# A change to a kernel

A Trainium2 kernel in raw Bass. Each change is traced through the code before it is run; then its result is given, and at the end why.

## The inputs

The reference program's inputs, by name, type and shape:

~~~text
x: float32 [12500, 256]
src: int32 [200000]
dst: int32 [200000]
edge_weight: float32 [200000]
L0_gnn_W: float32 [256, 256]
L0_gnn_b: float32 [256]
L0_gnn_W1: float32 [256, 256]
L0_gnn_b1: float32 [256]
L0_gnn_W2: float32 [256, 256]
L0_gnn_b2: float32 [256]
L0_mix_w_qkv: float32 [256, 768]
L0_mix_b_qkv: float32 [768]
L0_mix_kln_g: float32 [32]
L0_mix_kln_b: float32 [32]
L0_mix_vln_g: float32 [32]
L0_mix_vln_b: float32 [32]
L0_mix_w1: float32 [256, 256]
L0_mix_b1: float32 [256]
L0_mix_w2: float32 [256, 256]
L0_mix_b2: float32 [256]
L0_ffn_gamma: float32 [256]
L0_ffn_beta: float32 [256]
L0_ffn_Wr: float32 [256, 8]
L0_ffn_br: float32 [8]
L0_ffn_W1: float32 [8, 256, 512]
L0_ffn_b1: float32 [8, 512]
L0_ffn_W2: float32 [8, 512, 256]
L0_ffn_b2: float32 [8, 256]
~~~

## The kernel

This version passes the check below. Parts that the changes do not touch are left out, as marked.

~~~python
from contextlib import ExitStack
import concourse.bass as bass
from concourse import mybir
P = 128
N_NODES, D, N_EDGES = 12500, 256, 200000
HEADS, HEADC = 8, 32
N_EXPERTS, HIDDEN = 8, 512
EPS = 1e-5
DC = D // P
HC = HIDDEN // P
BLOCKS = -(-N_NODES // P)
assert BLOCKS % 2 == 0
NODES = BLOCKS * P
# ... lines 14 to 16 left out
STEP_TILES = 16
STEPS = 104
TILES = STEPS * STEP_TILES
# ... lines 20 to 23 left out
DST_BITS = 14
SPARE = 6
assert ((1 << DST_BITS) - NODES) % (SPARE * P) == 0 and NODES < 1 << DST_BITS and SPARE * D <= TILES
GRANULE_BITS = 3
GRANULE = 1 << GRANULE_BITS
LOT = 28
# ... lines 30 to 46 left out
SIDE = LOT // SIDES
# ... lines 48 to 53 left out
TOP = 2
X_UNROLL = 4
PARTS = (70, 28)
assert sum(PARTS) == BLOCKS
PART_FROM = (0, PARTS[0])
LOGIT_BLOCKS = -(-BLOCKS * N_EXPERTS // D)
assert PARTS[0] >= 2 * LOGIT_BLOCKS and LOGIT_BLOCKS % 2 == 0
GROUPS = len(PARTS) * N_EXPERTS
FIRST_TILES = PARTS[0] * TOP + N_EXPERTS - 1
# ... lines 63 to 68 stand in the diff
DOWN = HC * D + D
PLACE_CHUNK = 14
assert all(n % PLACE_CHUNK == 0 for n in PARTS)
BACK = 7
TAIL = 4
BACK_CHUNKS, TAIL_CHUNKS = PARTS[0] // BACK, PARTS[1] // TAIL
assert BACK_CHUNKS * BACK == PARTS[0] and TAIL_CHUNKS * TAIL == PARTS[1] and BACK_CHUNKS % 2 == 0
F32, I32, BF16 = mybir.dt.float32, mybir.dt.int32, mybir.dt.bfloat16
# ... lines 77 to 79 left out
def start_after(eng, sem, count):
    if not isinstance(count, int) or count > 0:
        eng.wait_ge(sem, count)
class Shared:
    pass
def gps_layer(nc, A, out):
    with ExitStack() as whole:
# ... lines 87 to 97 left out
        k.sb = lambda name, shape, dt=F32, ctx=whole: ctx.enter_context(nc.sbuf_tensor(name, shape, dt))
        k.ps = lambda name, shape, ctx: ctx.enter_context(nc.psum_tensor(name, shape, F32))
        k.records, k.granules = [], []
        for r in range(2):
            records = nc.dram_tensor(f"records{r}", [P * TILES // GRANULE, 2 * GRANULE], F32).ap()
            k.granules.append(records)
            k.records.append(records.rearrange("g (r w) -> (g r) w", w=2))
        k.place_dram = nc.dram_tensor("place_dram", [2, LOTS, BLOCKS], BF16).ap()
        k.places_dram = nc.dram_tensor("places_dram", [STEPS, STEP_TILES], I32).ap()
        k.xn_dram = nc.dram_tensor("xn_dram", [NODES + AHEAD * P, D], F32).ap()
# ... lines 108 to 114 stand in the diff
        k.ident = k.sb("ident", [P, P])
        k.ones = k.sb("ones", [P, P])
        k.eps = k.sb("eps", [P, 1])
        k.arena = k.sb("arena", [P, 7 * DC * D])
        parts = iter(range(0, 7 * DC * D, DC * D))
        wide = lambda: k.arena[:, bass.ds(next(parts), DC * D)].rearrange("p (c n) -> p c n", c=DC)
        k.gcn_w = wide()
# ... lines 122 to 137 left out
        with ExitStack() as sums:
# ... lines 139 to 146 left out
            def naturals(eng, n, count):
                _, values = nc.values_load_multi_w_load_instructions(
# ... lines 149 to 170 left out
def sort_phases(k, ctx):
# ... lines 172 to 174 left out
    def lent(columns, dt=F32):
        s.taken += columns
        assert s.taken <= BLOCKS * D
        return room[:, s.taken - columns:s.taken].bitcast(dt)
    s.lent = lent
# ... lines 180 to 182 left out
    s.before = lent(LOT * P // 2, BF16).rearrange("p (c e) -> p c e", e=P)
# ... lines 184 to 200 left out
def setup(k, s):
    nc, A = k.nc, k.A
    with ExitStack() as ctx:
        sb = lambda name, shape, dt=F32: k.sb(name, shape, dt, ctx)
        lent = s.lent
# ... lines 206 to 208 left out
        zero = lent(TILES)
# ... lines 210 to 225 left out
        row_i = sb("row_i", [P, 1], I32)
        row = sb("row", [P, 1])
# ... lines 228 to 277 left out
        zero_made, zeroed = k.sem("zero_made"), k.sem("zeroed")
# ... lines 279 to 291 left out
        with nc.Block() as block:
            @block.sync
            def _(sp):
# ... lines 295 to 300 left out
                sp.wait_ge(zero_made, 1)
                for r in range(2):
                    for half in range(2):
# ... lines 304 to 309 stand in the diff
                sp.dma_start(k.xn_dram[NODES:, :].rearrange("(t p) d -> p t d", p=P), pad).then_inc(zeroed, 16)
                sp.wait_ge(rows_cast, 1)
                with nc.allow_non_contiguous_dma(reason="rows of 98 words, two for each lot"):
# ... lines 313 to 316 left out
                sp.wait_ge(places_ready, 1)
                sp.dma_start(k.places_dram, places_i[0:STEPS, :]).then_inc(places_out, 16)
                sp.wait_ge(places_out, 16)
# ... lines 320 to 326 stand in the diff
                    for to, b in ((gcn_b, A["gnn_b"]), (gcn_b1, A["gnn_b1"]), (k.mix_b1, A["mix_b1"])):
                        act.dma_start(to[:, :], col(b)).then_inc(small_in, 16)
                    act.dma_start(bqkv[:, :], A["b_qkv"].rearrange("(a n) -> a n", a=1)).then_inc(small_in, 16)
# ... lines 330 to 343 left out
                with act.Fori(0, LOTS // 4) as i:
                    for r in range(4):
                        act.wait_ge(hist_done, 4 * i + r + 1 + HIST_CREDIT)
                        act.activation(s.counts[0:CNT_ROWS, bass.ds(4 * i + r, 1), :],
                                       ps_cnt[r][0:CNT_ROWS, 0:BLOCKS].unsqueeze(1), ACT.Copy).then_inc(cnt_copied, 1)
                for w, to in enumerate((gcn_WT, k.wqT)):
                    act.wait_ge(wT_ready, w + 1)
                    act.activation(to[:, :, :], psW[:, :, 0:D], ACT.Copy).then_inc(wT_copied, 1)
                act.wait_ge(folded, 1)
                act.activation(k.gcn_w[:, :, :], psO[:, :].rearrange("p (c n) -> p c n", c=DC),
                               ACT.Copy).then_inc(fold_copied, 1)
                act.wait_ge(turned_done, 1)
                act.activation(place_rows[:, :, :],
                               ps_cnt[3][0:LOTS, 0:2 * P].rearrange("p (j b) -> p j b", j=2)[:, :, 0:BLOCKS],
                               ACT.Copy).then_inc(rows_cast, 1)
            @block.gpsimd
            def _(pool):
                pool.iota(iota_i[:, :], pattern=[[1, P]], base=0, channel_multiplier=0).then_inc(iota_made, 1)
                pool.iota(step_tile_i[:, :], pattern=[[1, STEP_TILES]], base=0,
                          channel_multiplier=STEP_TILES).then_inc(iota_made, 1)
                pool.iota(row_i[:, :], pattern=[[0, 1]], base=-2, channel_multiplier=1).then_inc(iota_made, 1)
                pool.iota(granule_i[:, :], pattern=[[1, GROUPS_OUT * P]], base=0, channel_multiplier=0).then_inc(iota_made, 1)
                pool.iota(granule_col_i[:, :], pattern=[[P, GROUPS_OUT]], base=NOWHERE // 2,
                          channel_multiplier=1).then_inc(iota_made, 1)
                pool.memset(zero, 0.0).then_inc(zero_made, 1)
# ... lines 369 to 375 left out
                pool.affine_select(out=k.ident[:, :], in_=k.ident[:, :], compare_op=ALU.not_equal, fill=1.0,
                                   base=0, pattern=[[-1, P]], channel_multiplier=1).then_inc(diag_made, 1)
                pool.affine_select(out=tri[:, :], in_=tri[:, :], compare_op=ALU.is_gt, fill=0.0,
                                   base=0, pattern=[[1, P]], channel_multiplier=-1).then_inc(diag_made, 1)
                pool.affine_select(out=k.valid[:, :], in_=k.valid[:, :], compare_op=ALU.is_ge, fill=0.0,
                                   base=N_NODES - 1, pattern=[[-P, BLOCKS]],
                                   channel_multiplier=-1).then_inc(diag_made, 1)
                pool.affine_select(out=differ[:, :], in_=differ[:, :], compare_op=ALU.not_equal, fill=1.0,
                                   base=0, pattern=[[-1, P]], channel_multiplier=1).then_inc(diag_made, 1)
                pool.wait_ge(diag_made, 4)
                pool.affine_select(out=differ[:, :], in_=differ[:, :], compare_op=ALU.not_equal, fill=-1.0,
                                   base=1, pattern=[[-1, P]], channel_multiplier=1).then_inc(diag_made, 1)
            @block.vector
            def _(dve):
# ... lines 390 to 410 left out
                dve.tensor_copy(row[:, :], row_i[:, :]).then_inc(const_cast, 1)
# ... lines 412 to 415 left out
                dve.tensor_scalar(is_block[:, :], row[:, :], float(BLOCKS - 2), None, ALU.is_lt).then_inc(const_cast, 1)
                dve.tensor_scalar(s.before[0:CNT_ROWS, :, :],
                                  k.iota_row[0:CNT_ROWS, 0:LOT].unsqueeze(2).to_broadcast([CNT_ROWS, LOT, P]),
                                  row[0:CNT_ROWS, :], None, ALU.is_gt).then_inc(const_cast, 1)
# ... lines 420 to 424 left out
                dve.tensor_scalar(tmp_i, src, P - 1, 14, ALU.bitwise_and, ALU.logical_shift_left).then_inc(piece_done, 1)
                dve.wait_ge(piece_done, 1)
                dve.tensor_copy(s.pieces[:, 0, :], tmp_i).then_inc(piece_done, 1)
                dve.tensor_scalar(block_i, dst, (P - 1) << 7, None, ALU.bitwise_and).then_inc(piece_done, 1)
                dve.wait_ge(piece_done, 3)
                dve.tensor_copy(s.pieces[:, 1, :], block_i).then_inc(piece_done, 1)
                dve.tensor_scalar(tmp_i, dst, P - 1, None, ALU.bitwise_and).then_inc(piece_done, 1)
# ... lines 432 to 442 left out
                dve.tensor_scalar(edges_i[:, :], upto[:, LOTS - 1:LOTS], float(P - 1), None, ALU.add).then_inc(offs, 1)
# ... lines 444 to 447 left out
                dve.tensor_scalar(odd_i[:, :], ahead_i[:, :], GRANULE - 1, None, ALU.bitwise_and).then_inc(offs, 1)
# ... lines 449 to 461 left out
                dve.tensor_scalar(run3_i[:, :], run_i[:, :], float(GRANULE - 1), None, ALU.add).then_inc(offs, 1)
# ... lines 463 to 610 left out
    ctx = ExitStack()
    with ctx:
        sb = lambda name, shape, dt=F32: k.sb(name, shape, dt, ctx)
# ... lines 614 to 627 left out
        lane2 = sb("sort_lane2", [P, LOT, 2], BF16)
# ... lines 629 to 821 left out
def degrees_rows_table(k):
    nc, A = k.nc, k.A
    TRIPS = TILES // P
    GROUP = P // 2
# ... lines 826 to 836 left out
    HIGH, LOW = P // 32, 32
    EW_PIECES = 3
    WIDE = EW_PIECES * HIGH
    HALF_BANK = GROUP // 2
    READY = [BLOCKS * P * j // TILES_USED for j in range(TRIPS)] + [BLOCKS]
    assert TRIPS * P == TILES and HALF_BANK * WIDE <= 512 and HEAD + 1 == LEAD and LEAD + 3 < NORMS <= GROUPS_T + LEAD
    assert all(READY[j + 1] <= NORM * (2 * j + 2 + LEAD) for j in range(TRIPS))
    with ExitStack() as ctx:
        sb = lambda name, shape, dt=F32: k.sb(name, shape, dt, ctx)
        lent = k.acc[:, BLOCKS - 2 * TRIPS:, :].rearrange("p (r g) w -> p r g w", r=2)
# ... lines 847 to 867 left out
        of_block = sb("rows_of_block", [P, 2, BLOCKS])
        at_high = sb("rows_at_high", [P, GROUP, HIGH], BF16)
        at_low = sb("rows_at_low", [P, 2, GROUP, LOW], BF16)
        weighted = sb("rows_weighted", [P, 2, GROUP, EW_PIECES, HIGH], BF16)
# ... lines 872 to 910 left out
        ready = lambda j: range(READY[j], READY[j + 1])
# ... lines 912 to 920 left out
        with nc.Block() as block:
# ... lines 922 to 1214 left out
            def _(pe):
# ... lines 1216 to 1235 left out
                for g in range(GROUPS_T + 2):
                    r = g % 2
                    if g < GROUPS_T:
# ... lines 1239 to 1241 left out
                        for t in range(GROUP):
                            at = t % HALF_BANK * WIDE
# ... lines 1244 to 1266 left out
def gather_and_mix(k):
# ... lines 1268 to 1276 left out
    SLOT = STEP_TILES // 2
    WIDE = P + 1
    with ExitStack() as ctx:
        sb = lambda name, shape, dt=F32: k.sb(name, shape, dt, ctx)
        idx = sb("idx", [P, 2, STEP_TILES], I32)
# ... lines 1282 to 1291 left out
        zeros = sb("zeros2", [P, 512])
# ... lines 1293 to 1325 left out
        two = lambda bank: bank.rearrange("p (c n) -> p c n", c=2)
# ... lines 1327 to 1329 left out
        xl = two(kv[:, :, :, :].rearrange("p u c n -> p (u c n)")[:, 0:2 * D])
        pair_xT = xn[:, :, :].rearrange("p (u h) d -> p u h d", u=2)
        both = range(2)
        got = [k.sem(f"row_in{t}") for t in range(STEP_TILES)]
# ... lines 1334 to 1337 left out
        rows_out, x1_out, consts_in = k.sem("rows_out"), k.sem("x1_out"), k.sem("consts_in")
# ... lines 1339 to 1341 left out
        (idx_done, loci_done, loc_done, ewt_done, gather_held) = (
            k.sem(name) for name in "idx_done loci_done loc_done ewt_done gather_held".split())
# ... lines 1344 to 1346 left out
        (mask_made, kv_step, kvT_done, B_done, B_copied, M_done, mix_ready) = (
            k.sem(name) for name in "mask_made kv_step kvT_done B_done B_copied M_done mix_ready".split())
# ... lines 1349 to 1354 left out
        by_node = lambda a: a.rearrange("(p t) d -> p t d", p=P)
# ... lines 1356 to 1384 left out
        with nc.Block() as block:
            @block.sync
            def _(sp):
# ... lines 1388 to 1393 left out
                with sp.Fori(0, FULL) as j:
                    for q in range(LOOKAHEAD):
                        m = LOOKAHEAD * j + q
                        sp.wait_ge(k_turned, m + 1)
                        sp.dma_start(xn[:, q:q + 1, :],
                                     by_block(k.xn_dram)[:, bass.ds(m + LOOKAHEAD, 1), :]).then_inc(in_xn[q], 16)
# ... lines 1400 to 1405 left out
                def load_turned(i, u):
                    sp.dma_start(pair_xT[:, u, :, :], by_node(k.xT_dram)[:, bass.ds(2 * i, 2), :]).then_inc(in_xT[u], 16)
                def load_skip(i, u):
                    sp.dma_start(skip[:, u, :, :], by_node(k.skip_dram)[:, bass.ds(2 * i, 2), :]).then_inc(in_skip[u], 16)
                def put_x1(i):
# ... lines 1411 to 1417 stand in the diff
                def serve(i, u, more):
                    if more:
                        sp.wait_ge(mix_hid, i + 1)
# ... lines 1421 to 1431 left out
                sp.wait_ge(rows_out, 16 * PAIRS)
                sp.wait_ge(x1_out, 16 * PAIRS)
            @block.gpsimd
            def _(pool):
# ... lines 1436 to 1440 left out
                def gather_step(n, h):
                    pool.wait_ge(idx_done, n + 1)
                    for t in range(STEP_TILES):
# ... lines 1444 to 1446 left out
                        pool.indirect_dma_start(
                            out=rows[:, t, :], out_offset=None, in_=k.table,
                            in_offset=bass.IndirectOffsetOnAxis(idx[:, h, t:t + 1], 0)).then_inc(got[t], 16)
# ... lines 1450 to 1455 left out
            def _(act):
# ... lines 1457 to 1466 left out
                def deviations(m):
                    act.wait_ge(k_ss, m + 1)
                    start_after(act, k_rs, m)
                    act.activation(sd[:, :], ss[:, :], ACT.Sqrt, bias=k.eps[:, :],
                                   scale=1.0 / HEADC).then_inc(k_sd, 1)
                def aggregated(n, i):
# ... lines 1473 to 1475 left out
                    for h in both:
                        act.activation(h7[:, h:h + 1, :], k.acc[:, bass.ds(2 * i + h, 1), :], ACT.Copy,
                                       scale=k.dinv[:, bass.ds(2 * i + h, 1)]).then_inc(h7_done, 1)
# ... lines 1479 to 1483 left out
                def transposed(i):
                    act.wait_ge(h7T_done, i + 1)
                    start_after(act, gcn_hid, i)
                    act.activation(h7T, ps_T, ACT.Copy).then_inc(h7T_copied, 1)
# ... lines 1488 to 1492 left out
                def deviation(i):
                    act.wait_ge(mv_done, 2 * i + 2)
                    start_after(act, rstd_done, i)
                    act.activation(std[:, :], mv[:, :, 1], ACT.Sqrt, bias=eps2[:, :], scale=1.0 + EPS).then_inc(std_done, 1)
# ... lines 1497 to 1536 left out
            def _(dve):
                dve.memset(eps2[:, :], EPS * EPS).then_inc(eps2_made, 1)
                dve.memset(zeros[:, :], 0.0).then_inc(kv_consts, 1)
                dve.memset(kv[:, :, :, P:], 1.0).then_inc(kv_consts, 1)
                def unpack(h, n):
                    now = k.recs[:, bass.ds(n * STEP_TILES, STEP_TILES), :]
                    dve.tensor_scalar(idx[:, h, :], now[:, :, 0], (1 << DST_BITS) - 1, None,
                                      ALU.bitwise_and).then_inc(idx_done, 1)
                    dve.tensor_scalar(loc_i[:, h, :], now[:, :, 0], DST_BITS, None,
                                      ALU.logical_shift_right).then_inc(loci_done, 1)
# ... lines 1547 to 1549 left out
                def make_pick(h, t):
                    made = dve.tensor_scalar(pick[:, h, t, :], k.iota_row[:, :], loc[:, h, t:t + 1], ewt[:, h, t:t + 1],
# ... lines 1552 to 1554 left out
                def places_of(n):
                    _, places = nc.values_load_multi_w_load_instructions(
# ... lines 1557 to 1661 left out
                def step(n, h, mode, base, q, turn):
# ... lines 1663 to 1670 left out
                    for t in range(STEP_TILES):
                        make_pick(1 - h, t)
                        half, at = t // SLOT, t % SLOT
# ... lines 1674 to 1699 left out
            def _(pe):
# ... lines 1701 to 1786 left out
                def turn_rows(i):
                    pe.wait_ge(xl_done, 2 * i + 2)
                    start_after(pe, lgb_done, i)
                    turn_pair(ps_f, xl).then_inc(f_done, 1)
# ... lines 1791 to 1812 left out
                def step(n, h, mode, base, q, turns):
# ... lines 1814 to 1817 left out
                    for t in range(STEP_TILES):
                        pe.wait_ge(got[t], 16 * (n + 1))
# ... lines 1820 to 1828 left out
                        half, at = t // SLOT, t % SLOT
# ... lines 1830 to 1846 left out
def route(k):
    nc = k.nc
    with ExitStack() as ctx:
        sb = lambda name, shape, dt=F32: k.sb(name, shape, dt, ctx)
# ... lines 1851 to 1858 left out
        free = k.acc[:, LOGIT_BLOCKS:PARTS[0], :].rearrange("p t d -> p (t d)")
        SLOT = 2 * TOP
        halves = range(len(PARTS))
        size = N_EXPERTS * TOP * BLOCKS
        keep, count = (k.arena[:, n * size:(n + 1) * size] for n in range(2))
        def of_part(t, f):
            begin = N_EXPERTS * TOP * PART_FROM[f]
# ... lines 1866 to 1872 left out
        base = sb("base4", [P, GROUPS])
# ... lines 1874 to 1877 left out
        tile_no_i = sb("tile_no_i", [P, X_TILES], I32)
        tile_no = sb("tile_no", [P, X_TILES], BF16)
        lane_no = sb("lane_no", [P, P], BF16)
        tile_of_i = sb("tile_of_i", [P, 2], I32)
        tile_of = sb("tile_of", [P, 2])
# ... lines 1883 to 1923 stand in the diff
        by_row = lambda f, j: of_part(hit, f).rearrange("p e (j b) -> p e j b", j=TOP)[:, :, j, :].rearrange("p e b -> p b e")
        by_group = lambda t, f: t[:, f * N_EXPERTS:(f + 1) * N_EXPERTS].unsqueeze(2).to_broadcast(
# ... lines 1926 to 1932 stand in the diff
            def _(sp):
                for e in range(N_EXPERTS):
# ... lines 1935 to 1939 left out
                        sp.dma_start(b1, k.A["b1"][e].rearrange("(c p) -> p c", p=P)).then_inc(k.weights_in, 16)
            @block.scalar
# ... lines 1942 to 1952 stand in the diff
                for f in halves:
                    pool.memset(of_part(keep, f)[:, :, 1:], 1.0).then_inc(made, 1)
# ... lines 1955 to 1966 stand in the diff
                pool.memset(powers[:, :, :], 0.0).then_inc(powers_made, 1)
                for u in range(X_UNROLL + 1):
                    pool.wait_ge(powers_made, 1 + 2 * u)
                    for h in range(2):
                        pool.affine_select(out=powers[:, h, :], in_=powers[:, h, :], compare_op=ALU.not_equal,
                                           fill=float(GROUPS ** u), base=P * h - u, pattern=[[-X_UNROLL, X_TRIPS]],
                                           channel_multiplier=1).then_inc(powers_made, 1)
            @block.vector
            def _(dve):
                steps = [0]
                def after_last(op):
                    op.then_inc(step, 1)
                    steps[0] += 1
                    dve.wait_ge(step, steps[0])
                after_last(dve.tensor_scalar(rev[:, :], k.iota_row[:, 0:N_EXPERTS], -1.0, float(N_EXPERTS), ALU.mult, ALU.add))
                rev_all = rev[:, :].unsqueeze(1).to_broadcast(shape)
                for j in range(TOP):
# ... lines 1984 to 1987 left out
                    for f in halves:
                        after_last(dve.tensor_tensor(by_row(f, j), of_half(rev_all, f), of_half(per_row(first[:, :]), f), ALU.is_equal))
                        if j + 1 < TOP:
                            after_last(dve.scalar_tensor_tensor(out=of_half(logits, f), in0=by_row(f, j), scalar=LOWEST,
                                                                in1=of_half(logits, f), op0=ALU.mult, op1=ALU.add))
                dve.tensor_tensor(gap[:, :], best[:, 1, :], best[:, 0, :], ALU.subtract).then_inc(gap_done, 1)
# ... lines 1994 to 2002 stand in the diff
                after_last(dve.tensor_scalar(den[:, :], e2[:, :], 1.0, None, ALU.add))
                after_last(dve.reciprocal(k.gate_w[:, 0, :], den[:, :]))
                after_last(dve.tensor_tensor(k.gate_w[:, 1, :], k.gate_w[:, 0, :], e2[:, :], ALU.mult))
# ... lines 2006 to 2008 left out
                after_last(dve.tensor_scalar(total_i[:, 0:E], early, float(P - 1), None, ALU.add))
                after_last(dve.tensor_tensor(total_i[:, E:], total_i[:, 0:E], late, ALU.add))
                after_last(dve.tensor_scalar(tiles_i[:, :], total_i[:, :], 7, None, ALU.arith_shift_right))
                after_last(dve.tensor_copy(tiles[:, :], tiles_i[:, :]))
# ... lines 2013 to 2019 stand in the diff
                for f in halves:
                    after_last(dve.scalar_tensor_tensor(out=base[:, f * E:(f + 1) * E], in0=tile_start[:, 0:E], scalar=float(P),
                                                        in1=ps_n[:, f * E:(f + 1) * E], op0=ALU.mult, op1=ALU.add))
                after_last(dve.tensor_tensor(base[:, E:], base[:, E:], early, ALU.add))
                after_last(dve.tensor_scalar(limit[:, :], tile_end[:, 0:E], float(P), None, ALU.mult))
                after_last(dve.scalar_tensor_tensor(out=beyond[:, :], in0=tile_start[:, E:], scalar=float(P), in1=limit[:, :],
# ... lines 2026 to 2030 left out
                after_last(dve.tensor_tensor(of_part(count, 1), of_part(count, 1), over, ALU.add))
                after_last(dve.tensor_tensor(count, count, hit[:, :], ALU.mult))
                for f in halves:
                    after_last(dve.tensor_reduce(place[:, TOP * PART_FROM[f]:TOP * (PART_FROM[f] + PARTS[f])],
                                                 of_part(count, f).rearrange("p e i -> p i e"), AX.X, ALU.add))
                pos = pos_i
# ... lines 2037 to 2085 stand in the diff
                pe.wait_ge(made, ALL_MADE)
                for f in halves:
                    last = of_part(count, f)[:, :, TOP * PARTS[f] - 1]
                    pe.matmul(ps_n[:, f * N_EXPERTS:(f + 1) * N_EXPERTS], tri[:, :], last, start=True, stop=True)
                    total = pe.matmul(ps_n[:, GROUPS + f * N_EXPERTS:GROUPS + (f + 1) * N_EXPERTS], k.ones[:, :], last,
# ... lines 2091 to 2115 stand in the diff
        sb = lambda name, shape, dt=F32: k.sb(name, shape, dt, ctx)
        spans = iter(range(0, k.arena.shape[1], D))
        def room(slots, columns):
            taken = [next(spans) for _ in range(slots * columns // D)]
# ... lines 2120 to 2123 left out
        Y_RING = 4
# ... lines 2125 to 2128 left out
        idx = sb("idx5", [P, X_UNROLL, 1], I32)
        spot = sb("spot5", [P, Y_RING, 1], I32)
        BACK_ROWS = 1 + TOP
        behind = 2 * BACK_ROWS * BACK
        back = k.acc[:, 0:behind, :].rearrange("p (h r b) d -> p h r b d", h=2, r=BACK_ROWS)
        TAILS = (PARTS[0] - behind) // (TOP * TAIL)
# ... lines 2135 to 2141 stand in the diff
        (idx_done, x_done, xT_copied, up_copied, down_copied, hid_done, gelu_done, down_done, y_done,
         held) = (
            k.sem("tile_" + name) for name in (
                "idx_done x_done xT_copied up_copied down_copied hid_done gelu_done down_done y_done "
                "held").split())
        got = [k.sem(f"xrow_in{u}") for u in range(X_UNROLL)]
        y_out = [k.sem(f"y_out{j}") for j in range(Y_RING)]
# ... lines 2149 to 2182 left out
        with nc.Block() as block:
            @block.sync
            def _(sp):
# ... lines 2186 to 2197 left out
                for j in range(Y_RING):
                    sp.wait_ge(y_out[j], 16 * STORED)
# ... lines 2200 to 2208 left out
                for j in range(Y_RING):
                    sp.wait_ge(y_out[j], 16 * X_TILES // Y_RING)
                for c in range(TAIL_CHUNKS):
                    if c >= TAILS:
                        sp.wait_ge(tail_added, TOP * TAIL * (c - TAILS + 1))
                    at = PARTS[0] + c * TAIL
                    for j in range(TOP):
                        sp.dma_start(tails[:, c % TAILS, j, :, :], y_v[j][:, at:at + TAIL, :]).then_inc(tail_in[c], 16)
                for h in range(2):
                    sp.wait_ge(back_out[h], 16 * BACK * (BACK_CHUNKS // 2))
            @block.gpsimd
            def _(pool):
                def gather(t, u):
# ... lines 2222 to 2229 stand in the diff
                    pool.wait_ge(spots_done, t + 1)
                    pool.wait_ge(y_done, t + 1)
                    pool.sem_inc(held, 1)
                    pool.indirect_dma_start(out=k.y_rows, out_offset=bass.IndirectOffsetOnAxis(spot[:, u, 0:1], 0),
                                            in_=y[:, u, :], in_offset=None, bounds_check=TOP * SLOT_ROWS - 1,
                                            oob_is_err=False).then_inc(y_out[u], 16)
                for u in range(X_UNROLL):
                    gather(u, u)
                gather(X_UNROLL, 0)
                trips(pool, body)
            @block.scalar
            def _(act):
                def transposed(t, slot):
                    act.wait_ge(x_done, t + 1)
                    start_after(act, hid_done, t - 1)
                    for c in range(DC):
                        act.activation(xT[:, slot, c * P:(c + 1) * P], ps_x[slot][:, c * P:(c + 1) * P], ACT.Identity,
                                       scale=k.gb[:, 0, c:c + 1], bias=k.gb[:, 1, c:c + 1]).then_inc(xT_copied, 1)
# ... lines 2248 to 2258 left out
                for c in range(TAIL_CHUNKS):
                    act.wait_ge(tail_added, TOP * TAIL * (c + 1))
                    for n in range(PARTS[0] + c * TAIL, PARTS[0] + (c + 1) * TAIL):
                        act.dma_start(out_v[:, bass.ds(k.natural(act, n), 1), :], k.acc[:, n:n + 1, :]).then_inc(tail_out, 16)
                act.wait_ge(tail_out, 16 * TAIL * TAIL_CHUNKS)
            @block.vector
            def _(dve):
                for u in range(X_UNROLL):
                    dve.tensor_copy(idx[:, u, :], ids[:, u, 0:1]).then_inc(idx_done, 1)
                dve.wait_ge(k.weights_in, 16 * N_WEIGHTS)
                def finish(t, u, uses):
# ... lines 2270 to 2273 left out
                    dve.tensor_copy(spot[:, u:u + 1, :], ids[:, bass.ds(t + X_UNROLL, 1), 1:2]).then_inc(spots_done, 1)
                def next_indices(t, u):
                    dve.wait_ge(x_done, t + 1)
                    dve.tensor_copy(idx[:, u:u + 1, :], ids[:, bass.ds(t + X_UNROLL, 1), 0:1]).then_inc(idx_done, 1)
                expert = [dve.snap(dve.value_load(k.expert_words[0:1, 0:1]) & (N_EXPERTS - 1))]
                dve.tensor_copy(up_now[:, 0:1, :], k.up_all[:, bass.ds(expert[0], 1), :]).then_inc(up_copied, 1)
                def body(t, u, i):
# ... lines 2281 to 2286 left out
                    dve.tensor_copy(down_now[:, slot:slot + 1, :], k.down_all[:, bass.ds(e[0], 1), :]).then_inc(down_copied, 1)
                    start_after(dve, gelu_done, HC * t)
                    dve.tensor_copy(up_now[:, 1 - slot:2 - slot, :], k.up_all[:, bass.ds(e[1], 1), :]).then_inc(up_copied, 1)
# ... lines 2290 to 2323 left out
            def _(pe):
                def turn(t, u, i):
                    pe.wait_ge(got[u], 16 * (i + 1))
# ... lines 2327 to 2363 left out
def kernel(**inputs):
# ... lines 2365 to 2367 left out
    def padded(a, n, fill):
# ... lines 2369 to 2386 left out
~~~

## The check

Each version is built for the chip and then run in the instruction-level simulator with its race detector on. The run must end, and the outputs must be finite and agree with the reference within bounds. A version can fail by a data race, a semaphore race, a deadlock, NaN or inf, wrong values, a read of memory that it has not written, or a refusal by the build. The simulator fills memory that was never written with NaN and refuses most reads of bytes that still belong to an earlier tile.

## Change 1, to the kernel above

~~~diff
--- before.py
+++ after.py
@@ -63,6 +63,10 @@
 SLOT_BITS = 14
 SLOT_ROWS = 1 << SLOT_BITS
 SKIPPED = 1 << 17
+ROW_STEP = 1 << 7
+FIRST_FIELD = 18
+assert P == ROW_STEP and FIRST_FIELD + BLOCKS <= ROW_STEP and P * ROW_STEP == SLOT_ROWS
+assert FIRST_FIELD % SPARE == 0 and (ROW_STEP - FIRST_FIELD - BLOCKS) % SPARE == 0
 X_TILES = -(-(BLOCKS * TOP + N_EXPERTS - 1) // X_UNROLL) * X_UNROLL
 X_TRIPS = X_TILES // X_UNROLL
 UP = DC * HIDDEN + HC
@@ -108,7 +112,7 @@
         k.table = nc.dram_tensor("table", [1 << DST_BITS, D], F32).ap()
         k.skip_dram = nc.dram_tensor("skip_dram", [NODES, D], F32).ap()
         k.xT_dram = nc.dram_tensor("xT_dram", [NODES, D], F32).ap()
-        k.ffn_rows = nc.dram_tensor("ffn_rows", [NODES, D], F32).ap()
+        k.ffn_rows = nc.dram_tensor("ffn_rows", [SLOT_ROWS, D], F32).ap()
         k.x1_rows = nc.dram_tensor("x1_rows", [NODES, D], F32).ap()
         k.y_rows = nc.dram_tensor("y_rows", [TOP * SLOT_ROWS, D], F32).ap()
         k.iota_row = k.sb("iota_row", [P, P])
@@ -304,6 +308,9 @@
                         sp.dma_start(k.records[r].rearrange("(p t) w -> p (t w)", p=P)[:, half * TILES:(half + 1) * TILES],
                                      zero).then_inc(zeroed, 16)
                 spare = zero[:, 0:SPARE * D].rearrange("p (t d) -> p t d", d=D)
+                padded = k.ffn_rows.rearrange("(p t) d -> p t d", p=P)
+                for at in (*range(0, FIRST_FIELD, SPARE), *range(FIRST_FIELD + BLOCKS, ROW_STEP, SPARE)):
+                    sp.dma_start(padded[:, at:at + SPARE, :], spare).then_inc(zeroed, 16)
                 for at in range(NODES, 1 << DST_BITS, SPARE * P):
                     sp.dma_start(k.table[at:at + SPARE * P, :].rearrange("(t p) d -> p t d", p=P), spare).then_inc(zeroed, 16)
                 pad = zero[:, 0:AHEAD * D].rearrange("p (t d) -> p t d", d=D)
@@ -320,7 +327,7 @@
                 sp.dma_start(k.places[:, :], k.places_dram.rearrange("(o b) t -> o (b t)", o=1)).then_inc(places_in, 16)
                 sp.wait_ge(places_in, 16)
                 sp.wait_ge(place_in, 16)
-                sp.wait_ge(zeroed, 80 + 16 * len(range(NODES, 1 << DST_BITS, SPARE * P)))
+                sp.wait_ge(zeroed, 160 + 16 * len(range(NODES, 1 << DST_BITS, SPARE * P)))
             @block.scalar
             def _(act):
                 with nc.allow_non_contiguous_dma(reason="columns of a few hundred words"):
@@ -1411,7 +1418,7 @@
                     sp.dma_start(by_node(k.x1_rows)[:, bass.ds(2 * i, 2), :], k.acc[:, bass.ds(2 * i, 2), :]).then_inc(x1_out, 16)
                 def put_rows(i):
                     sp.wait_ge(xl_done, 2 * i + 2)
-                    sp.dma_start(by_node(k.ffn_rows)[:, bass.ds(2 * i, 2), :], xl).then_inc(rows_out, 16)
+                    sp.dma_start(by_node(k.ffn_rows)[:, bass.ds(2 * i + FIRST_FIELD, 2), :], xl).then_inc(rows_out, 16)
                 for u in both:
                     load_turned(u, u)
                     load_skip(u, u)
@@ -1883,41 +1890,40 @@
         tile_e = sb("tile_e", [P, 2])
         begun = sb("begun4", [P, 2, GROUPS - 1])
         powers = sb("powers4", [P, 2, X_TRIPS])
-        row_i = sb("row4_i", [P, 1], I32)
-        row = sb("row4", [P, 1])
-        entry_i = sb("entry_i", [P, TOP * BLOCKS, 2], I32)
+        FEW = 7
+        code_i = sb("code4_i", [P, BLOCKS // FEW], I32)
+        code = sb("code4", [P, TOP, BLOCKS // FEW])
         pos_i = free[:, 0:TOP * BLOCKS].bitcast(I32)
-        used, second, joint, plain = (free[:, 256 * n:256 * n + X_TILES] for n in range(1, 5))
-        FEW = 7
+        joint = free[:, 256:256 + X_TILES]
+        word = joint.bitcast(I32)
+        of_block, of_choice, unused = (free[:, 256 * n:256 * n + X_TILES].bitcast(I32) for n in range(2, 5))
         SPANS = ((0, FIRST_TILES + FIRST_TILES % 2), (0, X_TILES))
         widest = max(end - start for start, end in SPANS)
         assert all((end - start) % 2 == 0 and end <= X_TILES <= 256 for start, end in SPANS) and all(n % FEW == 0 for n in PARTS)
-        CHUNKS_P = [(f, TOP * PART_FROM[f] + j * PARTS[f] + i) for f in halves for j in range(TOP)
-                    for i in range(0, PARTS[f], FEW)]
+        CHUNKS_P = [(f, TOP * PART_FROM[f] + j * PARTS[f] + i, j, (PART_FROM[f] + i) // FEW) for f in halves
+                    for j in range(TOP) for i in range(0, PARTS[f], FEW)]
         assert BLOCKS * TOP <= 256
         taken = [5 * 256]
         def lent(n):
             begin = taken[0]
             taken[0] += n // 2
             return free[:, begin:begin + n // 2].bitcast(BF16)
-        at_lane, at_lane_row, at_lane_entry = (
-            lent(2 * FEW * P).rearrange("p (m b l) -> p m b l", m=2, b=FEW) for _ in range(3))
+        at_lane, coded = (lent(2 * FEW * P).rearrange("p (m b l) -> p m b l", m=2, b=FEW) for _ in range(2))
         at_tile = lent(2 * FEW * widest).rearrange("p (m b l) -> p m b l", m=2, b=FEW)
-        zeros = lent(X_TILES)
-        entry2, lane2, tile2 = (lent(2 * TOP * BLOCKS).rearrange("p (n two) -> p n two", two=2) for _ in range(3))
+        zeros = lent(512)
+        lane2, tile2 = (lent(2 * TOP * BLOCKS).rearrange("p (n two) -> p n two", two=2) for _ in range(2))
         later = N_EXPERTS * TOP * PARTS[1]
         over = free[:, taken[0]:taken[0] + later].rearrange("p (e i) -> p e i", e=N_EXPERTS)
         assert taken[0] + later <= (PARTS[0] - LOGIT_BLOCKS) * D and len(PARTS) == 2
         ps_n = k.ps("ps4_n", [P, 512], ctx)
-        ps_row = k.ps("ps4_row", [P, 512], ctx)
-        ps_entry = k.ps("ps4_entry", [P, 512], ctx)
+        ps_code = [k.ps(f"ps4_code{c}", [P, 512], ctx) for c in range(-(-FEW // 2))]
         ps_word = k.ps("ps4_word", [P, 512], ctx)
-        of_row, of_entry = ps_row[:, 0:X_TILES], ps_entry[:, 0:X_TILES]
+        of_few = [ps_code[b // 2][:, b % 2 * 256:][:, 0:X_TILES] for b in range(FEW)]
         (step, gap_done, e2_done, tri_made, made, counted, prefix_done, routed, lane_made, tile_made, placed, powers_made,
-         all_placed, zeros_made, entry_weighted, row_weighted, ids_step, tile_counted, words_done, words_kept) = (
+         zeros_made, coded_done, ids_step, tile_counted, words_done, words_kept) = (
             k.sem("route_" + name) for name in (
                 "step gap_done e2_done tri_made made counted prefix_done routed lane_made tile_made placed powers_made "
-                "all_placed zeros_made entry_weighted row_weighted ids_step tile_counted words_done words_kept").split())
+                "zeros_made coded_done ids_step tile_counted words_done words_kept").split())
         shape = [P, BLOCKS, N_EXPERTS]
         per_row = lambda t: t.unsqueeze(2).to_broadcast(shape)
         of_half = lambda t, f: t[:, PART_FROM[f]:PART_FROM[f] + PARTS[f], :]
@@ -1926,7 +1932,8 @@
             [P, N_EXPERTS, TOP * PARTS[f]])
         logits = k.logits
         LOWEST = -3.0e38
-        ALL_MADE = 2 * len(PARTS) + 1 + 2 + TOP * len(PARTS) + 1
+        CODED = 4
+        ALL_MADE = 2 * len(PARTS) + 1 + 2 + 1
         twos = lambda a: a.rearrange("p (n two) -> p n two", two=2)
         with nc.Block() as block:
             @block.sync
@@ -1942,11 +1949,12 @@
             def _(act):
                 act.wait_ge(gap_done, 1)
                 act.activation(e2[:, :], gap[:, :], ACT.Exp).then_inc(e2_done, 1)
-                for n in range(len(CHUNKS_P)):
+                act.wait_ge(routed, CODED)
+                for n, (f, at, j, c) in enumerate(CHUNKS_P):
                     m = n % 2
                     act.wait_ge(lane_made, n + 1)
                     start_after(act, placed, n - 1)
-                    act.activation(at_lane_row[:, m, :, :], at_lane[:, m, :, :], ACT.Copy, scale=row[:, :]).then_inc(row_weighted, 1)
+                    act.activation(coded[:, m, :, :], at_lane[:, m, :, :], ACT.Copy, scale=code[:, j, c:c + 1]).then_inc(coded_done, 1)
             @block.gpsimd
             def _(pool):
                 pool.memset(tri[:, :], 1.0).then_inc(tri_made, 1)
@@ -1955,12 +1963,8 @@
                     pool.memset(of_part(keep, f)[:, :, 0:1], 0.0).then_inc(made, 1)
                 pool.iota(tile_no_i[:, :], pattern=[[1, X_TILES]], base=0, channel_multiplier=0).then_inc(made, 1)
                 pool.iota(tile_of_i[:, :], pattern=[[P, 2]], base=0, channel_multiplier=1).then_inc(made, 1)
-                pool.iota(row_i[:, :], pattern=[[0, 1]], base=1, channel_multiplier=1).then_inc(made, 1)
-                for f in halves:
-                    for j in range(TOP):
-                        begin = TOP * PART_FROM[f] + j * PARTS[f]
-                        pool.iota(entry_i[:, begin:begin + PARTS[f], :], pattern=[[1, PARTS[f]], [0, 2]],
-                                  base=PART_FROM[f] + j * BLOCKS, channel_multiplier=0).then_inc(made, 1)
+                pool.iota(code_i[:, :], pattern=[[FEW * ROW_STEP, BLOCKS // FEW]], base=FIRST_FIELD * ROW_STEP,
+                          channel_multiplier=1).then_inc(made, 1)
                 pool.wait_ge(tri_made, 1)
                 pool.affine_select(out=tri[:, :], in_=tri[:, :], compare_op=ALU.is_gt, fill=0.0,
                                    base=0, pattern=[[1, P]], channel_multiplier=-1).then_inc(made, 1)
@@ -1994,9 +1998,9 @@
                 dve.wait_ge(made, ALL_MADE)
                 dve.tensor_copy(tile_no[:, :], tile_no_i[:, :]).then_inc(routed, 1)
                 dve.tensor_copy(tile_of[:, :], tile_of_i[:, :]).then_inc(routed, 1)
-                dve.tensor_copy(row[:, :], row_i[:, :]).then_inc(routed, 1)
-                dve.tensor_copy(entry2[:, :, :], entry_i[:, :, :]).then_inc(routed, 1)
                 dve.tensor_copy(lane_no[:, :], k.iota_row[:, :]).then_inc(routed, 1)
+                after_last(dve.tensor_scalar(code[:, 0, :].bitcast(I32), code_i[:, :], 16, None, ALU.logical_shift_left))
+                dve.tensor_scalar(code[:, 1, :], code[:, 0, :], -1.0, None, ALU.mult).then_inc(routed, 1)
                 dve.memset(zeros[:, :], 0.0).then_inc(zeros_made, 1)
                 dve.tensor_tensor_scan(count, keep, hit[:, :], 0.0, ALU.mult, ALU.add).then_inc(counted, 1)
                 dve.wait_ge(e2_done, 1)
@@ -2013,7 +2017,7 @@
                 after_last(dve.tensor_tensor(tiles[:, E:], tiles[:, E:], tiles[:, 0:E], ALU.subtract))
                 after_last(dve.tensor_tensor_scan(tile_end[:, :], k.ones[:, 0:GROUPS], tiles[:, :], 0.0, ALU.mult, ALU.add))
                 after_last(dve.tensor_tensor(tile_start[:, :], tile_end[:, :], tiles[:, :], ALU.subtract))
-                dve.wait_ge(routed, 5)
+                dve.wait_ge(routed, 4)
                 for h in range(2):
                     dve.tensor_scalar(begun[:, h, :], tile_start[:, 1:], tile_of[:, h:h + 1], 0.0, ALU.is_le, ALU.add,
                                       accum_out=tile_e[:, h:h + 1]).then_inc(tile_counted, 1)
@@ -2037,49 +2041,47 @@
                 after_last(dve.tensor_scalar(pos, place, -1.0, None, ALU.add))
                 dve.tensor_scalar(lane_i, pos, P - 1, None, ALU.bitwise_and).then_inc(routed, 1)
                 dve.tensor_scalar(tile_i[:, :], pos, 7, None, ALU.logical_shift_right).then_inc(routed, 1)
-                dve.wait_ge(routed, 7)
+                dve.wait_ge(routed, 6)
                 in_two = lambda a: a.unsqueeze(2).to_broadcast([P, TOP * BLOCKS, 2])
                 dve.tensor_copy(lane2[:, :, :], in_two(lane_i)).then_inc(routed, 1)
                 dve.tensor_copy(tile2[:, :, :], in_two(tile_i[:, :])).then_inc(routed, 1)
-                dve.wait_ge(routed, 9)
-                for n, (f, at) in enumerate(CHUNKS_P):
+                dve.wait_ge(routed, 8)
+                for n, (f, at, j, c) in enumerate(CHUNKS_P):
                     m, (start, end) = n % 2, SPANS[f]
                     wide = [P, FEW, P // 2, 2]
                     narrow = [P, FEW, (end - start) // 2, 2]
                     by_lane = lambda t: t[:, m, :, :].rearrange("p b (l two) -> p b l two", two=2)
                     of_entries = lambda t, shape: t[:, at:at + FEW, :].unsqueeze(2).to_broadcast(shape)
-                    start_after(dve, row_weighted, n - 1)
+                    start_after(dve, coded_done, n - 1)
                     dve.tensor_tensor(by_lane(at_lane), twos(lane_no[:, :]).unsqueeze(1).to_broadcast(wide),
                                       of_entries(lane2, wide), ALU.is_equal).then_inc(lane_made, 1)
                     start_after(dve, placed, n - 1)
                     dve.tensor_tensor(at_tile[:, m, :, 0:end - start].rearrange("p b (l two) -> p b l two", two=2),
                                       twos(tile_no[:, start:end]).unsqueeze(1).to_broadcast(narrow),
                                       of_entries(tile2, narrow), ALU.is_equal).then_inc(tile_made, 1)
-                    dve.wait_ge(lane_made, n + 1)
-                    dve.tensor_tensor(by_lane(at_lane_entry), by_lane(at_lane), of_entries(entry2, wide),
-                                      ALU.mult).then_inc(entry_weighted, 1)
                 gather_id, scatter_id = k.ids[:, 0:X_TILES, 0], k.ids[:, X_UNROLL:, 1]
                 dve.memset(k.ids[:, X_TILES:, 0], 0).then_inc(routed, 1)
                 dve.memset(k.ids[:, 0:X_UNROLL, 1], 0).then_inc(routed, 1)
                 dve.wait_ge(words_done, 1)
                 dve.tensor_copy(k.expert_words[0:1, :], ps_word[0:1, 0:X_TRIPS]).then_inc(words_kept, 1)
-                dve.wait_ge(all_placed, 1)
-                dve.tensor_scalar(second, of_entry, float(BLOCKS), None, ALU.is_ge).then_inc(ids_step, 1)
-                dve.tensor_copy(plain, of_entry).then_inc(ids_step, 1)
-                dve.tensor_scalar(used, of_row, 0.5, float(SKIPPED), ALU.is_lt, ALU.mult).then_inc(ids_step, 1)
+                for b in range(FEW):
+                    dve.wait_ge(placed, len(CHUNKS_P))
+                    if b == 0:
+                        after_last(dve.tensor_copy(joint, of_few[b]))
+                    else:
+                        after_last(dve.scalar_tensor_tensor(out=joint, in0=of_few[b], scalar=float(1 << b), in1=joint,
+                                                            op0=ALU.mult, op1=ALU.add))
+                dve.tensor_scalar(gather_id, word, 16 - 7, (P - 1) * ROW_STEP, ALU.logical_shift_right, ALU.bitwise_and).then_inc(ids_step, 1)
+                dve.tensor_scalar(of_block, word, 23, ROW_STEP - 1, ALU.logical_shift_right, ALU.bitwise_and).then_inc(ids_step, 1)
+                dve.tensor_scalar(of_choice, word, 31 - SLOT_BITS, SLOT_ROWS, ALU.logical_shift_right,
+                                  ALU.bitwise_and).then_inc(ids_step, 1)
+                dve.tensor_scalar(unused, joint, 0.0, float(SKIPPED), ALU.is_equal, ALU.mult).then_inc(ids_step, 1)
                 dve.wait_ge(ids_step, 2)
-                dve.scalar_tensor_tensor(out=joint, in0=of_row, scalar=float(BLOCKS), in1=plain, op0=ALU.mult,
-                                         op1=ALU.add).then_inc(ids_step, 1)
+                dve.tensor_tensor(gather_id, gather_id, of_block, ALU.add).then_inc(ids_step, 1)
                 dve.wait_ge(ids_step, 4)
-                dve.scalar_tensor_tensor(out=plain, in0=second, scalar=-float(BLOCKS), in1=joint, op0=ALU.mult,
-                                         op1=ALU.add).then_inc(ids_step, 1)
-                dve.wait_ge(ids_step, 5)
-                dve.tensor_scalar(gather_id, plain, -float(BLOCKS), 0.0, ALU.add, ALU.max).then_inc(ids_step, 1)
-                dve.scalar_tensor_tensor(out=joint, in0=second, scalar=float(SLOT_ROWS), in1=plain, op0=ALU.mult,
-                                         op1=ALU.add).then_inc(ids_step, 1)
-                dve.wait_ge(ids_step, 7)
-                dve.scalar_tensor_tensor(out=scatter_id, in0=joint, scalar=-float(BLOCKS), in1=used, op0=ALU.add,
-                                         op1=ALU.add).then_inc(ids_step, 1)
+                dve.tensor_tensor(unused, unused, of_choice, ALU.add).then_inc(ids_step, 1)
+                dve.wait_ge(ids_step, 6)
+                dve.tensor_tensor(scatter_id, gather_id, unused, ALU.add).then_inc(ids_step, 1)
             @block.tensor
             def _(pe):
                 pe.wait_ge(counted, 1)
@@ -2091,25 +2093,21 @@
                                       start=True, stop=True)
                 total.then_inc(prefix_done, 1)
                 pe.wait_ge(zeros_made, 1)
-                for bank in (of_row, of_entry):
-                    pe.matmul(bank, zeros[:, 0:P], zeros[:, :], start=True, stop=False, skip_group_check=True)
+                for bank in ps_code:
+                    pe.matmul(bank[:, :], zeros[:, 0:P], zeros[:, :], start=True, stop=False, skip_group_check=True)
                 pe.wait_ge(tile_counted, 2)
                 pe.wait_ge(powers_made, 1 + 2 * (X_UNROLL + 1))
                 for h in range(2):
                     last = pe.matmul(ps_word[0:1, 0:X_TRIPS], tile_e[:, h:h + 1], powers[:, h, :], start=(h == 0), stop=(h == 1))
                 last.then_inc(words_done, 1)
-                for n, (f, at) in enumerate(CHUNKS_P):
+                for n, (f, at, j, c) in enumerate(CHUNKS_P):
                     m, (start, end) = n % 2, SPANS[f]
                     pe.wait_ge(tile_made, n + 1)
-                    for weighted, ready, bank in ((at_lane_row, row_weighted, of_row), (at_lane_entry, entry_weighted, of_entry)):
-                        pe.wait_ge(ready, n + 1)
-                        for b in range(FEW):
-                            last = pe.matmul(bank[:, start:end], weighted[:, m, b, :], at_tile[:, m, b, 0:end - start],
-                                             start=False, stop=False, skip_group_check=True)
+                    pe.wait_ge(coded_done, n + 1)
+                    for b in range(FEW):
+                        last = pe.matmul(of_few[b][:, start:end], coded[:, m, b, :], at_tile[:, m, b, 0:end - start],
+                                         start=False, stop=n + 1 == len(CHUNKS_P), skip_group_check=True)
                     last.then_inc(placed, 1)
-                for bank in (of_row, of_entry):
-                    last = pe.matmul(bank, zeros[:, 0:P], zeros[:, :], start=False, stop=True, skip_group_check=True)
-                last.then_inc(all_placed, 1)
 def experts(k):
     nc, A = k.nc, k.A
     with ExitStack() as ctx:
@@ -2135,7 +2133,8 @@
         tails = k.acc[:, behind:behind + TAILS * TOP * TAIL, :].rearrange("p (h r b) d -> p h r b d", h=TAILS, r=TOP)
         out_v = k.out.rearrange("(t p) d -> p t d", p=P)
         x1_v = k.x1_rows.rearrange("(p t) d -> p t d", p=P)
-        y_v = [k.y_rows[j * SLOT_ROWS:j * SLOT_ROWS + NODES, :].rearrange("(p t) d -> p t d", p=P) for j in range(TOP)]
+        y_v = [k.y_rows[j * SLOT_ROWS:(j + 1) * SLOT_ROWS, :].rearrange("(p t) d -> p t d", p=P)[:, FIRST_FIELD:FIRST_FIELD + BLOCKS, :]
+               for j in range(TOP)]
         ps_x = [k.ps(f"ps5_x{j}", [P, 512], ctx) for j in range(2)]
         ps_h = [k.ps(f"ps5_h{j}", [P, 512], ctx) for j in range(2)]
         ps_y = [k.ps(f"ps5_y{j}", [P, 512], ctx) for j in range(2)]
@@ -2222,8 +2221,7 @@
                     pool.wait_ge(idx_done, t + 1)
                     pool.sem_inc(held, 1)
                     pool.indirect_dma_start(out=xrow[:, u, :], out_offset=None, in_=k.ffn_rows,
-                                            in_offset=bass.IndirectOffsetOnAxis(idx[:, u, 0:1], 0),
-                                            bounds_check=NODES - 1, oob_is_err=False).then_inc(got[u], 16)
+                                            in_offset=bass.IndirectOffsetOnAxis(idx[:, u, 0:1], 0)).then_inc(got[u], 16)
                 def body(t, u, i):
                     if not (isinstance(t, int) and t + 1 + X_UNROLL >= X_TILES):
                         gather(t + 1 + X_UNROLL, (u + 1) % X_UNROLL)
~~~

### Trace

1. Hunks in order.
   - Constants: `ROW_STEP = 128`, `FIRST_FIELD = 18` and two asserts.
   - `k.ffn_rows` grows from `NODES` to `SLOT_ROWS` rows.
   - `setup`, SP: zero DMAs into the padding of `ffn_rows`; the `zeroed` wait goes from 80 to 160.
   - `put_rows`: block index shifted by `FIRST_FIELD`.
   - `route` buffers: `row*` and `entry_i` go; `code_i`, `code`, `coded`, `word`, `of_block`, `of_choice`, `unused` come; `zeros` is 512 wide; PSUM has four `ps_code` banks for two; `all_placed`, `entry_weighted`, `row_weighted` go, `coded_done` comes.
   - ACT: waits `routed` 4, then writes `coded` with scale `code[:, j, c:c+1]`.
   - Pool: one iota for `code_i`; `ALL_MADE` changes.
   - DVE: `code` built, `routed` waits renumbered, entry product removed, decode rewritten.
   - PE: seven half-bank accumulators; the closing zero matmuls go.
   - `experts`: `y_v` re-sliced; the gather's bounds check removed.

2. Constants. 12500 nodes give BLOCKS = 98. 18 + 98 = 116 ≤ 128, 128·128 = 16384 = `SLOT_ROWS`, 18 % 6 = 0, (128 − 116) % 6 = 0. All asserts hold, and `SPARE` is defined earlier.

3. Zeroing. `range(0, 18, 6)` gives 3 DMAs and `range(116, 128, 6)` gives 2. Each is [128, 6, 256] from `spare`, 1536 of the 1664 columns of `zero`, behind `zero_made`. Earlier there were 4 record DMAs plus the `xn_dram` pad, 5·16 = 80; five more make 160. The SP wait therefore needs every increment. Any other wait on `zeroed` would stand in lines left out.

4. Encoding. `code_i[p, c]` = (18 + 7c)·128 + p, at most 109·128 + 127 = 14079. Shifted left by 16 it is an fp32 with biased exponent 18 + 7c and top seven mantissa bits p; the low 16 bits are zero, so bf16 holds it exactly. Could it be subnormal or infinite? Exponents run from 18 to 115 after the scaling by 2^b, so neither. The shift runs in raw-bit mode on int32, which the Trainium skill describes as exact. `code[:, 1, :]` is the negation, read only after `after_last` has waited for the shift.

5. `made`: 4 keep memsets, 3 iotas, 1 affine_select make 8; `ALL_MADE` = 4 + 1 + 2 + 1 = 8. `code_i` is thus complete before DVE reads it.

6. `routed`: `tile_no` 1, `tile_of` 2, `lane_no` 3, negated code 4. ACT waits for `CODED` = 4. Can a later increment replace one of these? The next ones, for `lane_i` and `tile_i`, follow `dve.wait_ge(routed, 4)`, so no. Then 6, and after `lane2`/`tile2`, 8: the chain agrees. ACT sends `e2_done` before waiting for `routed`, and DVE reaches `routed` 4 before waiting for `e2_done`, so there is no cycle.

7. Chunk ring. `CHUNKS_P` has 2·(10 + 4) = 28 entries. n = 0, 1: `start_after` counts are −1 and 0, no wait. n = 2: DVE waits `coded_done` ≥ 1, so ACT has read `at_lane[0]`; `at_tile[0]` waits `placed` ≥ 1. ACT waits `lane_made` ≥ 3 and `placed` ≥ 1 before rewriting `coded[0]`. PE waits `tile_made` 3 and `coded_done` 3. At n = 27 the counts are 26, 26, 28, 28. The removed `lane_made` wait guarded only the entry product, which is gone too. With one producer per semaphore no count can be met by another source.

8. Indices. For f = 1, j = 1, i = 21: `at` = 140 + 28 + 21 = 189, c = 91 // 7 = 13, so b = 6 is entry 195, block 97, exponent 109 + 6 = 115. `code` has 14 columns, so c = 13 is in range. The sign carries j.

9. PSUM. `of_few[6]` is `ps_code[3][:, 0:204]`; `of_few[5]` is columns 256 to 459 of bank 2. X_TILES = 204. With `ps_n` and `ps_word` six banks are named here; whether outer ones live is not printed, though `experts` names six as well. Two accumulators share a bank: does one clear the other's bits? Only the zero matmul over all 512 columns has `start=True`; afterwards every matmul is `start=False`, so bits stay set and values add. `zeros` is now 512 bf16, matching the moving operand, and `zeros_made` guards it.

10. Closing. Do the missing final matmuls leave DVE reading early? `last` is b = 6 and increments `placed`; matmuls complete in program order by the Trainium skill, so `placed` 28 covers all seven accumulators. The last chunk spans 0:204 with `stop=True`. Nothing reads the columns past 204 of a half, and that skill says `last_mm` has no observable effect.

11. Joining. Each (lane, tile) receives at most one entry, so every sum is one value plus zeros. `joint = of_few[b]·2^b + joint` has one PSUM input, and `after_last` separates the in-place steps. Signed zeros from 0·(−code): even if −0 survived, `is_equal` 0.0 yields SKIPPED, and 131072 + 16384 is still beyond 32767.

12. Decode. word >> 9 & 0x3F80 gives p·128; word >> 23 & 127 gives 18 + block; word >> 17 & 0x4000 gives choice·16384. An unused slot has gather id 0: row 0, is it written? It is p = 0, t = 0, zeroed in step 3. `ids_step`: 2 precedes the block add, 4 precedes the `unused` add, 6 precedes the last add. Adds stay below 2^24, exact in fp32. `word` and `joint` are the same bytes, written before.

13. Space. `joint` to `unused` occupy 256 to 1280 and lending starts at 1280, so no overlap. Lent columns are 1792 + 1428 + 256 + 392, less than before; SBUF names shrink too.

14. `put_rows` writes p·128 + 18 + t, which the gather id names. The largest id is 127·128 + 115 = 16371 < 16384, so the dropped bounds check loses nothing. `y_v[j]` reads j·16384 + p·128 + 18 + t, where scatter ids point. Entries of `y_rows` beyond blocks 18 to 115 are never read.

15. Weighing. No fault was found in the printed lines. The riskiest new access is the gather of `ffn_rows` row 0 by unused lanes, closed by `sp.dma_start(padded[:, at:at + SPARE, :], spare)`. The remaining doubt lies in the PSUM columns past 204, outer PSUM use and left-out lines. The forecast is that the version passes.

Verdict before the run: it passes the check (chance of passing: 86 in 100).

### Result

The version passed the check. It also gave the right result on a Trainium2 chip.

## Why change 1 passed

A near version failed with a data race:

~~~text
RaceCondition: Single-core race (core 0)
WRITE(y_rows) without proper synchronization with prior op WRITE(y_rows) that updates y_out0 to 816, but this WRITE only waited on y_out0 >= 800 since its last clear or decrement (1856 increments before that are not counted). Both are SDMA packets (numbered per (queue, engine) ring, over the whole run, in the order their producers registered them): prior is packets on SWDGE queue 0 (qPoolDynamic) engines 7,8,9,10,11,12,13,14,15 (#2348 on engine 0); current is packets on SWDGE queue 0 (qPoolDynamic) engines 0,1,2,3,4,5,6,7,8,9,10,11,12,13,14,15 (#2349 on engine 0): the two DMAs spray these byte [cut]
[cut]
~~~

From that version to this one (the hunks that bear on the fault; 2 others are left out):

~~~diff
--- before.py
+++ after.py
@@ -63,7 +63,9 @@
 SLOT_BITS = 14
 SLOT_ROWS = 1 << SLOT_BITS
+SKIPPED = 1 << 17
 ROW_STEP = 1 << 7
-FIRST_FIELD = 16
+FIRST_FIELD = 18
 assert P == ROW_STEP and FIRST_FIELD + BLOCKS <= ROW_STEP and P * ROW_STEP == SLOT_ROWS
+assert FIRST_FIELD % SPARE == 0 and (ROW_STEP - FIRST_FIELD - BLOCKS) % SPARE == 0
 X_TILES = -(-(BLOCKS * TOP + N_EXPERTS - 1) // X_UNROLL) * X_UNROLL
 X_TRIPS = X_TILES // X_UNROLL
@@ -1893,5 +1897,5 @@
         joint = free[:, 256:256 + X_TILES]
         word = joint.bitcast(I32)
-        of_block, of_choice = (free[:, 256 * n:256 * n + X_TILES].bitcast(I32) for n in range(2, 4))
+        of_block, of_choice, unused = (free[:, 256 * n:256 * n + X_TILES].bitcast(I32) for n in range(2, 5))
         SPANS = ((0, FIRST_TILES + FIRST_TILES % 2), (0, X_TILES))
         widest = max(end - start for start, end in SPANS)
@@ -2072,8 +2076,11 @@
                 dve.tensor_scalar(of_choice, word, 31 - SLOT_BITS, SLOT_ROWS, ALU.logical_shift_right,
                                   ALU.bitwise_and).then_inc(ids_step, 1)
+                dve.tensor_scalar(unused, joint, 0.0, float(SKIPPED), ALU.is_equal, ALU.mult).then_inc(ids_step, 1)
                 dve.wait_ge(ids_step, 2)
                 dve.tensor_tensor(gather_id, gather_id, of_block, ALU.add).then_inc(ids_step, 1)
                 dve.wait_ge(ids_step, 4)
-                dve.tensor_tensor(scatter_id, gather_id, of_choice, ALU.add).then_inc(ids_step, 1)
+                dve.tensor_tensor(unused, unused, of_choice, ALU.add).then_inc(ids_step, 1)
+                dve.wait_ge(ids_step, 6)
+                dve.tensor_tensor(scatter_id, gather_id, unused, ALU.add).then_inc(ids_step, 1)
             @block.tensor
             def _(pe):
@@ -2223,5 +2230,6 @@
                     pool.sem_inc(held, 1)
                     pool.indirect_dma_start(out=k.y_rows, out_offset=bass.IndirectOffsetOnAxis(spot[:, u, 0:1], 0),
-                                            in_=y[:, u, :], in_offset=None).then_inc(y_out[u], 16)
+                                            in_=y[:, u, :], in_offset=None, bounds_check=TOP * SLOT_ROWS - 1,
+                                            oob_is_err=False).then_inc(y_out[u], 16)
                 for u in range(X_UNROLL):
                     gather(u, u)
~~~

Unused lanes are where this decode could most easily break. A lane that no entry fills decodes to gather id 0, and without a correction its scatter id would be row 0 as well, or 16384 if the sum kept a negative zero.

That is the near version: `scatter_id` was `gather_id` plus `of_choice`, and the scatter had no bounds check. Unused lanes of different tiles then write the same padding row of `y_rows`. The reuse of `y[:, u, :]` orders scatters that share a `y_out[u]`, but nothing printed orders a scatter after the three just before it, which are on different ones. The message reports WRITE against WRITE on `y_rows`, with `y_out0` at 816 = 16·51 (the 51st scatter on slot 0) and a wait for only 800. The second DMA is likely another slot's; the cut message does not name it.

Here `dve.tensor_scalar(unused, joint, 0.0, float(SKIPPED), ALU.is_equal, ALU.mult)` adds 131072 to unused lanes. The scatter's `bounds_check=TOP * SLOT_ROWS - 1, oob_is_err=False` sets the limit at 32767, so those lanes write nothing. Used ids are distinct rows. The deciding rule, that two unordered writes to the same bytes are a race, comes from the message; the Trainium skill's page on DMA likewise says that nothing orders DMAs across the 16 engines.

The trace in hindsight. The forecast was right. Step 11 decided it: `SKIPPED` plus 16384 is 147456, still above 32767, so unused lanes are dropped even with a negative zero. The trace did not say what the skip prevents, overlapping scatters into one row of `y_rows`, and step 15 named the gather of row 0 as the riskiest access instead. Recounted: `made` 8, `routed` 4, 6 and 8, 28 chunks, X_TILES 204, the lent columns, largest id 16371. Steps 3 and 9 touched left-out lines: other waits on `zeroed`, and PSUM held outside `route`. The pass settles that the banks fit.

To carry over. When a change re-encodes scatter ids, trace the value that an unused lane decodes to. Check that it falls outside the scatter's bounds check, rather than on one shared row that several unordered scatters would write.
